# SBUF layout of the main-loop buffers: a further 1 KiB per partition in the reused region

A Trainium2 kernel in raw Bass, reviewed for correctness before it was run.

## The reference

~~~python
import numpy as np
import jax
import jax.numpy as jnp
def _softmax(x, axis=-1):
    return jax.nn.softmax(x, axis=axis)
def _gelu(x):
    return jax.nn.gelu(x, approximate=True)
def _silu(x):
    return jax.nn.silu(x)
def _sigmoid(x):
    return jax.nn.sigmoid(x)
def _layernorm(x, axis=-1, eps=1e-05):
    m = jnp.mean(x, axis=axis, keepdims=True)
    v = jnp.var(x, axis=axis, keepdims=True)
    return (x - m) / jnp.sqrt(v + eps)
def _scatter_add(tgt, idx, src, axis=0):
    return tgt.at[idx].add(src)
def _segment_sum(src, seg, n):
    return jax.ops.segment_sum(src, seg, n)
kernel_name = 'mk_xattn_seq_d1_seqx_r2_ce3723'
def setup_inputs(seed: int=0):
    np.random.seed(seed)
    _w = jnp.asarray
    def _rec_inputs():
        import jax
        import jax.numpy as jnp
        _rk = jax.random.key(seed)
        x = -0.000296 + 1 * jax.random.normal(jax.random.fold_in(_rk, 1), (2, 2048, 640), jnp.float32)
        _lenS = 2048 - jax.random.randint(jax.random.fold_in(_rk, 7), (2,), 0, max(1, 2048 // 4) + 1, jnp.int32)
        _lenS2 = 154 - jax.random.randint(jax.random.fold_in(_rk, 8), (2,), 0, max(1, 154 // 4) + 1, jnp.int32)
        _ctx_2048P = jax.random.normal(jax.random.fold_in(_rk, 11), (2, 16, 1024), jnp.float32)
        _ctx_2048c = jax.random.dirichlet(jax.random.fold_in(_rk, 511), 0.3 * jnp.ones((16,), jnp.float32), (2, 154))
        _ctx_2048t = jnp.einsum('bsk,bkd->bsd', _ctx_2048c, _ctx_2048P)
        _ctx_2048t = _ctx_2048t * jax.lax.rsqrt(jnp.mean(jnp.square(_ctx_2048t)) + 1e-12) * 0.953939
        ctx_2048 = 0.00118529 + 0.99962 * (_ctx_2048t + 0.3 * jax.random.normal(jax.random.fold_in(_rk, 611), (2, 154, 1024), jnp.float32))
        fside_Bx4x4_0 = jax.random.uniform(jax.random.fold_in(_rk, 12), (2, 4, 4), jnp.float32, 0.0, 0.981965)
        return (x, ctx_2048, fside_Bx4x4_0)
    x, ctx_2048, fside_Bx4x4_0 = _rec_inputs()
    def _L0_xattn_setup():
        import jax, jax.numpy as jnp
        import numpy as np
        HEADS = 20
        NUM_IP_TOKENS = 4
        NUM_DUMMY_TOKENS = 4
        IP_SCALE = 1.0
        ASPECT_RATIO = 1.0
        NEG = -10000.0
        def _grid_hw(seq_len, aspect_ratio):
            width = int((seq_len / aspect_ratio) ** 0.5)
            height = seq_len // width
            while width * height != seq_len:
                if width * height < seq_len:
                    width += 1
                else:
                    width -= 1
                height = seq_len // width
            return (height, width)
        def _sdpa(q, k, v, mask=None):
            dh = q.shape[-1]
            scores = jnp.einsum('bhqd,bhkd->bhqk', q, k) / jnp.sqrt(jnp.asarray(dh, q.dtype))
            if mask is not None:
                scores = scores + mask
            probs = jax.nn.softmax(scores, axis=-1)
            return jnp.einsum('bhqk,bhkd->bhqd', probs, v)
        def _split_heads(x, heads):
            b, l, d = x.shape
            return x.reshape(b, l, heads, d // heads).transpose(0, 2, 1, 3)
        def _merge_heads(x):
            b, h, l, dh = x.shape
            return x.transpose(0, 2, 1, 3).reshape(b, l, h * dh)
        def _ip_mask(bbox, batch_size, seq_len, dtype):
            M = bbox.shape[1]
            height, width = _grid_hw(seq_len, ASPECT_RATIO)
            x = jnp.linspace(0.0, 1.0, width, dtype=dtype)
            y = jnp.linspace(0.0, 1.0, height, dtype=dtype)
            yg, xg = jnp.meshgrid(y, x, indexing='ij')
            xg = xg.reshape(-1)
            yg = yg.reshape(-1)
            x1, y1, x2, y2 = (bbox[..., 0:1], bbox[..., 1:2], bbox[..., 2:3], bbox[..., 3:4])
            inside = (xg >= x1) & (xg <= x2) & (yg >= y1) & (yg <= y2)
            ip_mask = jnp.where(inside, 0.0, NEG).astype(dtype)
            ip_mask = jnp.transpose(ip_mask, (0, 2, 1))[:, None]
            ip_mask = jnp.repeat(ip_mask, NUM_IP_TOKENS // M, axis=-1)
            dummy = jnp.where(jnp.any(inside, axis=1), NEG, 0.0).astype(dtype)
            dummy = jnp.repeat(dummy[:, None, :, None], NUM_DUMMY_TOKENS, axis=-1)
            return jnp.concatenate([dummy, ip_mask], axis=-1)
        key = jax.random.key(seed)
        ks = jax.random.split(key, 12)
        B, S, D, C = (4, 2048, 640, 1024)
        text_len, M = (77, 4)
        hidden_states = jax.random.normal(ks[0], (B, S, D), jnp.float32)
        encoder_hidden_states = jax.random.normal(ks[1], (B, text_len + NUM_IP_TOKENS + NUM_DUMMY_TOKENS, C), jnp.float32)
        p1 = jax.random.uniform(ks[2], (B, M, 2), jnp.float32)
        p2 = jax.random.uniform(ks[3], (B, M, 2), jnp.float32)
        bbox = jnp.concatenate([jnp.minimum(p1, p2), jnp.maximum(p1, p2)], axis=-1)
        s = 0.02
        w_q = jax.random.normal(ks[4], (D, D), jnp.float32) * s
        w_k = jax.random.normal(ks[5], (C, D), jnp.float32) * s
        w_v = jax.random.normal(ks[6], (C, D), jnp.float32) * s
        w_k_ip = jax.random.normal(ks[7], (C, D), jnp.float32) * s
        w_v_ip = jax.random.normal(ks[8], (C, D), jnp.float32) * s
        w_out = jax.random.normal(ks[9], (D, D), jnp.float32) * s
        b_out = jnp.zeros((D,), jnp.float32)
        return {'hidden_states': hidden_states, 'encoder_hidden_states': encoder_hidden_states, 'bbox': bbox, 'w_q': w_q, 'w_k': w_k, 'w_v': w_v, 'w_k_ip': w_k_ip, 'w_v_ip': w_v_ip, 'w_out': w_out, 'b_out': b_out}
    _L0_xattn_all = _L0_xattn_setup()
    _L0_xattn_in = {k: v for k, v in _L0_xattn_all.items() if k in ('w_q', 'w_k', 'w_v', 'w_k_ip', 'w_v_ip', 'w_out', 'b_out')}
    del _L0_xattn_all
    return {'x': x, 'ctx_2048': ctx_2048, 'fside_Bx4x4_0': fside_Bx4x4_0, 'L0_xattn_w_q': _L0_xattn_in['w_q'], 'L0_xattn_w_k': _L0_xattn_in['w_k'], 'L0_xattn_w_v': _L0_xattn_in['w_v'], 'L0_xattn_w_k_ip': _L0_xattn_in['w_k_ip'], 'L0_xattn_w_v_ip': _L0_xattn_in['w_v_ip'], 'L0_xattn_w_out': _L0_xattn_in['w_out'], 'L0_xattn_b_out': _L0_xattn_in['b_out']}
def reference(x, ctx_2048, fside_Bx4x4_0, L0_xattn_w_q, L0_xattn_w_k, L0_xattn_w_v, L0_xattn_w_k_ip, L0_xattn_w_v_ip, L0_xattn_w_out, L0_xattn_b_out):
    import jax
    import jax.numpy as jnp
    def _L0_xattn_ref(hidden_states, encoder_hidden_states, bbox, w_q, w_k, w_v, w_k_ip, w_v_ip, w_out, b_out):
        import jax, jax.numpy as jnp
        import numpy as np
        HEADS = 20
        NUM_IP_TOKENS = 4
        NUM_DUMMY_TOKENS = 4
        IP_SCALE = 1.0
        ASPECT_RATIO = 1.0
        NEG = -10000.0
        def _grid_hw(seq_len, aspect_ratio):
            width = int((seq_len / aspect_ratio) ** 0.5)
            height = seq_len // width
            while width * height != seq_len:
                if width * height < seq_len:
                    width += 1
                else:
                    width -= 1
                height = seq_len // width
            return (height, width)
        def _sdpa(q, k, v, mask=None):
            dh = q.shape[-1]
            scores = jnp.einsum('bhqd,bhkd->bhqk', q, k) / jnp.sqrt(jnp.asarray(dh, q.dtype))
            if mask is not None:
                scores = scores + mask
            probs = jax.nn.softmax(scores, axis=-1)
            return jnp.einsum('bhqk,bhkd->bhqd', probs, v)
        def _split_heads(x, heads):
            b, l, d = x.shape
            return x.reshape(b, l, heads, d // heads).transpose(0, 2, 1, 3)
        def _merge_heads(x):
            b, h, l, dh = x.shape
            return x.transpose(0, 2, 1, 3).reshape(b, l, h * dh)
        def _ip_mask(bbox, batch_size, seq_len, dtype):
            M = bbox.shape[1]
            height, width = _grid_hw(seq_len, ASPECT_RATIO)
            x = jnp.linspace(0.0, 1.0, width, dtype=dtype)
            y = jnp.linspace(0.0, 1.0, height, dtype=dtype)
            yg, xg = jnp.meshgrid(y, x, indexing='ij')
            xg = xg.reshape(-1)
            yg = yg.reshape(-1)
            x1, y1, x2, y2 = (bbox[..., 0:1], bbox[..., 1:2], bbox[..., 2:3], bbox[..., 3:4])
            inside = (xg >= x1) & (xg <= x2) & (yg >= y1) & (yg <= y2)
            ip_mask = jnp.where(inside, 0.0, NEG).astype(dtype)
            ip_mask = jnp.transpose(ip_mask, (0, 2, 1))[:, None]
            ip_mask = jnp.repeat(ip_mask, NUM_IP_TOKENS // M, axis=-1)
            dummy = jnp.where(jnp.any(inside, axis=1), NEG, 0.0).astype(dtype)
            dummy = jnp.repeat(dummy[:, None, :, None], NUM_DUMMY_TOKENS, axis=-1)
            return jnp.concatenate([dummy, ip_mask], axis=-1)
        B, S, D = hidden_states.shape
        residual = hidden_states
        end_pos = encoder_hidden_states.shape[1] - (NUM_IP_TOKENS + NUM_DUMMY_TOKENS)
        text = encoder_hidden_states[:, :end_pos]
        ip_h = encoder_hidden_states[:, end_pos:]
        q = _split_heads(hidden_states @ w_q, HEADS)
        k = _split_heads(text @ w_k, HEADS)
        v = _split_heads(text @ w_v, HEADS)
        out_text = _sdpa(q, k, v)
        out_text = _merge_heads(out_text)
        mask_ip = _ip_mask(bbox, B, S, hidden_states.dtype)
        k_ip = _split_heads(ip_h @ w_k_ip, HEADS)
        v_ip = _split_heads(ip_h @ w_v_ip, HEADS)
        out_ip = _merge_heads(_sdpa(q, k_ip, v_ip, mask=mask_ip))
        out = out_text + IP_SCALE * out_ip
        out = out @ w_out + b_out
        out = out + residual
        return out
    x = _L0_xattn_ref(x, ctx_2048, fside_Bx4x4_0, L0_xattn_w_q, L0_xattn_w_k, L0_xattn_w_v, L0_xattn_w_k_ip, L0_xattn_w_v_ip, L0_xattn_w_out, L0_xattn_b_out)
    return x
_drawn_inputs = setup_inputs
def setup_inputs(seed=0):
    import zlib
    import numpy as np
    out = dict(_drawn_inputs(seed))
    spreads = {'L0_xattn_b_out': (0.0, 0.1)}
    factors = {'L0_xattn_w_k': 3.015}
    for name, (base, spread) in spreads.items():
        noise = np.random.default_rng([zlib.crc32(name.encode()), seed]).standard_normal(out[name].shape)
        drawn = base * np.exp(spread * noise) if base else spread * noise
        out[name] = jnp.asarray(drawn.astype(out[name].dtype))
    for name, factor in factors.items():
        out[name] = (out[name] * factor).astype(out[name].dtype)
    return out
~~~

## The kernel before

This version passed the check below.

Parts that the change does not touch are left out, as marked.

~~~python
from contextlib import ExitStack
import numpy as np
import concourse.bass as bass
from concourse import mybir
F32 = mybir.dt.float32
F32R = mybir.dt.float32r
BF16 = mybir.dt.bfloat16
F16 = mybir.dt.float16
ALU = mybir.AluOpType
ACT = mybir.ActivationFunctionType
AX_X = mybir.AxisListType.X
P = 128
BATCHES, SEQ, D = 2, 2048, 640
CTX, CTX_D = 154, 1024
HEADS, DH = 20, 32
IP = 8
DUMMIES = 4
TEXT = CTX - IP
REM = TEXT - P
TAIL = REM + IP
NEG = -10000.0
SCALE = float(np.float32(1.0) / np.sqrt(np.float32(DH)))
KC = D // P
CC = CTX_D // P
GROUPS = HEADS // 4
QB = 256
QT = QB // P
BLOCKS = BATCHES * SEQ // QB
PER_BATCH = BLOCKS // BATCHES
VW = DH + 1
V_PARTS = 3
VB = VW + DH
VALUES = VB + DH
P_SLOTS = 3
HALF = D // 2
ROW_MASK, ROW_MAX = 96, 104
STACK = 120
GRID_W, GRID_H = 64, 32
SET_A, SET_B = (0, 1, 2), (3, 4)
FRONT, BACK, NEXT = "front", "back", "next"
STEPS = [
    (BACK, "AUX", 0), (BACK, "S", 3, 0), (FRONT, "Q", 0), (BACK, "S", 3, 1), (FRONT, "Q", 1), (BACK, "S", 4, 0),
    (BACK, "ST", 0, 0), (BACK, "ST", 0, 1), (BACK, "S", 4, 1), (FRONT, "Q", 2), (BACK, "ST", 0, 2), (BACK, "ST", 1, 0),
    (BACK, "AUX", 1), (BACK, "ST", 1, 1), (FRONT, "Q", 3), (BACK, "PV", 0, 0), (BACK, "ST", 1, 2), (BACK, "ST", 2, 0),
    (BACK, "PV", 0, 1), (BACK, "ST", 2, 1), (BACK, "PV", 1, 0), (BACK, "ST", 2, 2), (BACK, "ST", 3, 0),
    (BACK, "PV", 1, 1), (BACK, "ST", 3, 1), (BACK, "PV", 2, 0), (BACK, "ST", 3, 2), (BACK, "PV", 2, 1),
    (BACK, "ST", 4, 0), (FRONT, "Q", 4), (BACK, "ST", 4, 1), (BACK, "ST", 4, 2), (BACK, "PV", 3, 0), (BACK, "PV", 3, 1),
    (NEXT, "X", 0), (BACK, "PV", 4, 0), (BACK, "PV", 4, 1), (FRONT, "S", 0, 0), (BACK, "AT", 0, 0), (BACK, "AT", 0, 1),
    (NEXT, "X", 1), (NEXT, "X", 2), (FRONT, "S", 0, 1), (BACK, "AT", 1, 0), (BACK, "AT", 1, 1), (BACK, "O", 0, 0),
    (FRONT, "S", 1, 0), (BACK, "O", 0, 1), (FRONT, "S", 1, 1), (BACK, "O", 1, 0), (FRONT, "S", 2, 0), (FRONT, "S", 2, 1),
    (BACK, "O", 1, 1),
]
X_CHUNKS = ((0, 2), (2, 4), (4, 5))
NX = len(X_CHUNKS)
AT_CHUNKS = ((0, 4), (4, 5))
V_UNITS = [(keys, c0, c1) for keys in ("ip", "rest", "batch 0", "batch 1") for c0, c1 in ((0, 512), (512, D))]
V_PLACES = {("X", 0): (0, 1), ("S", 1, 0): (2, 3), ("S", 2, 0): (4, 5), None: (6, 7)}
W_O_PLACE = ("S", 2, 0)
COUNTS = {0: (0, 3), 1: (3, 4), 3: (4, 7), 4: (7, 8)}
GENERAL = {"X": 1, "AUX": 1, "Q": 1}
SCORES = {"S": 2}
def uses(stage, table):
    return sum(table.get(s[1], 0) for s in STEPS if s[0] == stage)
GEN_F, GEN_B, GEN_N = (uses(stage, GENERAL) for stage in (FRONT, BACK, NEXT))
SC_F, SC_B = uses(FRONT, SCORES), uses(BACK, SCORES)
GEN_ALL = GEN_F + GEN_B + GEN_N
class Iteration:
    def __init__(self, t, stages, front_batch, back_batch):
        self.t, self.stages = t, stages
        self.front, self.back, self.next = (stage in stages for stage in (FRONT, BACK, NEXT))
        self.batch = {FRONT: front_batch, BACK: back_batch, NEXT: None}
        if isinstance(t, int) and t == 0:
            self.gen0, self.sc0 = GEN_N, 0
        else:
            self.gen0, self.sc0 = t * GEN_ALL + (GEN_N - GEN_B), t * (SC_F + SC_B) - SC_B
            if isinstance(t, int) and t == BLOCKS:
                self.gen0 -= GEN_N
        self.parity = (self.gen0 if isinstance(t, int) else GEN_N - GEN_B) % 2
    def steps(self, late=None):
        gen = sc = 0
        steps = []
        for stage, kind, *args in STEPS:
            if stage in self.stages:
                steps.append((stage, kind, args, gen, sc))
                gen += GENERAL.get(kind, 0)
                sc += SCORES.get(kind, 0)
        if late:
            places = [i + 0.5 + late[1] if step[1] == late[0] else i for i, step in enumerate(steps)]
            steps = [steps[i] for i in sorted(range(len(steps)), key=lambda i: places[i])]
        return steps
    def gen_after(self, kind, *args, use=0):
        for _, k, a, gen, _ in self.steps():
            if k == kind and tuple(a) == args:
                return self.gen0 + gen + use + 1
def iterations(engine, body):
    body(Iteration(0, (FRONT, NEXT), 0, 0))
    with engine.Fori(1, PER_BATCH) as t:
        body(Iteration(t, (FRONT, BACK, NEXT), 0, 0))
    body(Iteration(PER_BATCH, (FRONT, BACK, NEXT), 1, 0))
    with engine.Fori(PER_BATCH + 1, BLOCKS - 1) as t:
        body(Iteration(t, (FRONT, BACK, NEXT), 1, 1))
    body(Iteration(BLOCKS - 1, (FRONT, BACK), 1, 1))
    body(Iteration(BLOCKS, (BACK,), 1, 1))
def attention_kernel(nc, x, ctx, boxes, wq, wk, wv, wk_ip, wv_ip, wo, b_out,
                     c_ident, c_grid, c_rows, c_ones, c_pick, out):
    x_rows = x.rearrange("b s d -> (b s) d")
    out_rows = out.rearrange("b s d -> (b s) d")
    mask_dram = nc.dram_tensor("mask_scratch", (IP, BATCHES * SEQ), F32, kind="Internal").ap()
    with ExitStack() as stack:
        def sb(name, shape, dt=F32, where=stack):
            return where.enter_context(nc.sbuf_tensor(name, shape, dt))
        def sem(name):
            return stack.enter_context(nc.semaphore(name))
        ident = sb("ident", [P, P])
        with ExitStack() as setup:
            wq_raw, wo_raw = sb("wq_raw", [P, KC, D], where=setup), sb("wo_raw", [P, 2 * KC, D], where=setup)
        wq_lo = sb("wq_lo", [P, KC, D], F32R)
        wo_both = sb("wo_both", [P, 2 * KC, D], F32R)
        wo_hi, wo_lo = wo_both[:, 0:KC, :], wo_both[:, KC:2 * KC, :]
        wq_hi = sb("wq_hi", [P, KC, D], F32R)
        k_stack = [sb(f"k_stack{b}", [P, HEADS, CTX], F32R) for b in range(BATCHES)]
        k_tail = [sb(f"k_tail{b}", [P, HEADS, P], F32R) for b in range(BATCHES)]
        v_main = [sb(f"v_main{b}", [P, HEADS, VALUES], BF16) for b in range(BATCHES)]
        v_tail = [sb(f"v_tail{b}", [P, GROUPS, 8 * VW]) for b in range(BATCHES)]
        max_cols = [80, 16 * len(SET_B)]
        max_parts = [sb("max_parts_a", [P, QT, max_cols[0]], F32R), sb("max_parts_b", [P, QT, max_cols[1]], F32R)]
        neg_max = sb("neg_max", [P, QT, GROUPS, 8])
        x_in = sb("x_in", [P, QT, D])
        with ExitStack() as setup:
            ctx_main = sb("ctx_main", [P, BATCHES, CTX_D], where=setup)
            ctx_rest = sb("ctx_rest", [P, CTX_D], where=setup)
            mask = sb("mask", [IP, SEQ], where=setup)
            w_k_ip = sb("w_k_ip", [P, CC, D], where=setup)
            w_kv = sb("w_kv", [P, CC, D], where=setup)
            ctx_t = sb("ctx_t", [P, CC, BATCHES * CTX], where=setup)
            rest_t = sb("rest_t", [P, CC, BATCHES * TAIL], where=setup)
            small = sb("small", [16, 256], where=setup)
            pick = sb("pick", [16, BATCHES * IP], BF16, setup)
            with ExitStack() as first:
                row_raw = sb("row_raw", [STACK - ROW_MASK, 4 * CTX], where=first)
                row_consts = sb("row_consts", [STACK - ROW_MASK, 4 * CTX], F32R, first)
            v_rest = sb("v_rest", [BATCHES * REM, D], where=setup)
            v_rest_ip = sb("v_rest_ip", [BATCHES * IP, D], where=setup)
            v_left = sb("v_left", [P, 512], where=setup)
        w_v_ip = wo_raw[:, 0:CC, :]
        inside = wo_raw[0:9, CC:2 * KC, :].bitcast(BF16).rearrange("p a b -> p (a b)")[:, 0:SEQ]
        k_hi, k_lo = (k_tail[i][:].rearrange("p h k -> p (h k)")[:, 0:GROUPS * BATCHES * CTX]
                      .rearrange("p (g b k) -> p g b k", g=GROUPS, b=BATCHES) for i in range(2))
        xt_hi, xt_lo = sb("xt_hi", [P, KC, QB], F32R), sb("xt_lo", [P, KC, QB], F32R)
        q_hi, q_lo = sb("q_hi", [P, GROUPS, QB], F32R), sb("q_lo", [P, GROUPS, QB], F32R)
        q_stack = sb("q_stack", [P, HEADS, QB], F32R)
        aux_rows = [sb("aux_a", [16 * len(SET_A), QB], F32R), sb("aux_b", [16 * len(SET_B), QB], F32R)]
        p_lo = sb("p_lo", [P, P_SLOTS, 4, QB], F16)
        with ExitStack() as turns:
            at_hi_0, at_lo_0 = (sb(f"at_{part}_0", [P, QT, 4 * P], F32R, turns) for part in ("hi", "lo"))
            at_hi_1, at_lo_1 = (sb(f"at_{part}_1", [P, QT, P], F32R, turns) for part in ("hi", "lo"))
            at_hi, at_lo = (at_hi_0, at_hi_1), (at_lo_0, at_lo_1)
        p_whole = sb("p_whole", [P, 2, 2, QB])
        p_hi = sb("p_hi", [P, P_SLOTS, 4, QB], F16)
        p_tail = sb("p_tail", [P, P_SLOTS, QB])
        inv_den = sb("inv_den", [P, QT, 8])
        o_parts = sb("o_parts", [P, QT, 12, DH])
        attn = sb("attn", [P, QT, D])
        bias = sb("bias", [P, D])
        x_res = sb("x_res", [P, QT, D])
        out_sb = sb("out_sb", [P, QT, D])
        psum = stack.enter_context(nc.psum_tensor("psum", [P, 8 * 512], F32))
        bank = [psum[:, 512 * i:512 * (i + 1)] for i in range(8)]
        general, scores, product, scores_t = bank[0:2], bank[2:4], bank[4:6], bank[6:8]
        product_1 = [psum[:, 512 * (4 + qt):512 * (4 + qt) + 8 * VB].rearrange("p (e d) -> p e d", d=VB)[:, :, 0:VW]
                     for qt in range(QT)]
        product_2 = [bank[4 + qt][:, 0:4 * VB].rearrange("p (e d) -> p e d", d=VB)[:, :, VW:VB] for qt in range(QT)]
        s_ident, s_ctx, s_grid, s_rows = sem("ident_in"), sem("ctx_in"), sem("grid_in"), sem("stack_rows_in")
        s_ones_row = sem("ones_row_filled")
        s_row_raw, s_row_consts = sem("row_consts_in"), sem("row_consts_ready")
        s_wk = [sem(f"wk_in{g}") for g in range(GROUPS)]
        s_wv, s_wv_ip, s_wq, s_wo = sem("wv_in"), sem("wv_ip_in"), sem("wq_in"), sem("wo_in")
        s_ones, s_bias, s_fill, s_ktail_zero = sem("ones_in"), sem("bias_in"), sem("filled"), sem("k_tail_zero")
        s_ctx_tr, s_ctx_t, s_ctx_t_act = sem("ctx_transposed"), sem("ctx_t_ready"), sem("ctx_t_ready_act")
        s_kp, s_khi, s_klo = sem("k_product"), sem("k_hi_ready"), sem("k_lo_ready")
        s_kst = [sem(f"k_stack{b}_in") for b in range(BATCHES)]
        s_vp, s_vc, s_vt, s_ktail = sem("v_product"), sem("v_copied"), sem("v_tail_in"), sem("k_tail_ready")
        s_vsplit = sem("v_split")
        s_wsplit_hi, s_wsplit = sem("w_hi_ready"), sem("w_lo_ready")
        s_msk, s_cnt, s_mval = sem("mask_chain"), sem("mask_counts"), sem("mask_values")
        x_loaded, xt_ready, xh_done = sem("x_loaded"), sem("x_transposed"), sem("xt_hi_ready")
        gen_freed = sem("general_bank_freed")
        q_ready, qh_done = sem("q_product"), sem("q_hi_ready")
        stack_in = [sem("stack_a_in"), sem("stack_b_in")]
        s_ready, s_freed = sem("scores_ready"), sem("maxima_taken")
        split_hi, split_done = sem("max_hi_ready"), [sem("max_a_split"), sem("max_b_split")]
        aux_ready, aux_in = sem("maxima_transposed"), [sem("aux_a_in"), sem("aux_b_in")]
        norm_first = sem("first_part_normalised")
        p_split, att_half = sem("p_lo_ready"), sem("attn_half_ready")
        st_ready, exp_done = sem("scores_t_ready"), sem("exp_done")
        pv_ready, recip_done, norm_done, att_done = sem("pv_ready"), sem("recip_done"), sem("normalised"), sem("attn_ready")
        at_ready, ah_done, al_done = ([sem(f"{name}_{u}") for u in range(2)]
                                      for name in ("attn_transposed", "at_hi_ready", "at_lo_ready"))
        o_ready, out_done = sem("out_product"), sem("out_ready")
        stored = sem("dram_stored")
        xr_loaded, xr_ready = sem("x_res_loaded"), sem("x_res_biased")
        STACK_PARTS = ((0, "hi"), (32, "lo"), (64, "hi"))
        K_PARTS = ((0, k_hi), (32, k_hi), (64, k_lo))
        N_STACK_DMAS = 4 * len(STACK_PARTS) + 1
        def k_bank(g):
            return bank[5 + g % 3]
        def v_bank(n):
            return bank[4 + n % 4]
        def column_group(w, g):
            return w.rearrange("(c p) n -> p c n", p=P)[:, :, P * g:P * (g + 1)]
        block = stack.enter_context(nc.Block())
        @block.sync
        def _(sp):
            sp.dma_start(ctx_main[:], ctx[:, 0:P, :].rearrange("b p c -> p b c")).then_inc(s_ctx, 16)
            sp.dma_start(ident[:], c_ident).then_inc(s_ident, 16)
            for b in range(BATCHES):
                sp.dma_start(ctx_rest[REM * b:REM * (b + 1), :], ctx[b, P:TEXT, :]).then_inc(s_ctx, 16)
                o = BATCHES * REM + IP * b
                sp.dma_start(ctx_rest[o:o + IP, :], ctx[b, TEXT:CTX, :]).then_inc(s_ctx, 16)
            sp.dma_start(small[0:8, 0:4], boxes.rearrange("b m c -> (b m) c")).then_inc(s_grid, 16)
            sp.dma_start(small[0:8, 8:8 + GRID_W + GRID_H], c_grid).then_inc(s_grid, 16)
            sp.dma_start(small[0:9, 128:128 + BATCHES * IP], c_pick).then_inc(s_grid, 16)
            sp.dma_start(row_raw[:], c_rows).then_inc(s_row_raw, 16)
            for g in range(GROUPS):
                cols = slice(P * g, P * (g + 1))
                sp.dma_start(w_kv[:, :, cols], column_group(wk, g)).then_inc(s_wk[g], 16)
                sp.dma_start(w_k_ip[:, :, cols], column_group(wk_ip, g)).then_inc(s_wk[g], 16)
            sp.dma_start(wq_raw[:], wq.rearrange("(c p) n -> p c n", p=P)).then_inc(s_wq, 16)
            sp.dma_start(x_in[:], x_rows[0:QB, :].rearrange("(a p) d -> p a d", p=P)).then_inc(x_loaded, 16)
            sp.wait_ge(s_row_consts, 1)
            for b in range(BATCHES):
                sp.dma_start(k_stack[b][ROW_MASK:STACK, :, :].bitcast(F32).rearrange("p (g j) k -> p g (j k)", j=4),
                             row_consts[:].bitcast(F32).unsqueeze(1).to_broadcast([STACK - ROW_MASK, GROUPS, 4 * CTX])
                             ).then_inc(s_rows, 16)
                sp.dma_start(v_tail[b][:], c_ones.unsqueeze(1).to_broadcast([P, GROUPS, 8 * VW])).then_inc(s_ones, 16)
            for g in range(GROUPS):
                sp.wait_ge(s_kp, g + 1)
                sp.dma_start(w_kv[:, :, P * g:P * (g + 1)], column_group(wv, g)).then_inc(s_wv, 16)
                if g in (1, 4):
                    b = 0 if g == 1 else 1
                    sp.wait_ge(s_mval, 4 * (b + 1))
                    sp.dma_start(mask_dram[:, b * SEQ:(b + 1) * SEQ], mask[:]).then_inc(stored, 16)
            sp.dma_start(w_v_ip, wv_ip.rearrange("(c p) n -> p c n", p=P)).then_inc(s_wv_ip, 16)
            def keys_to_stack(b):
                for row, src in K_PARTS:
                    for j in range(4):
                        sp.dma_start(k_stack[b][row:row + DH, j:HEADS:4, :].bitcast(F32),
                                     src[DH * j:DH * (j + 1), :, b, :].bitcast(F32)).then_inc(s_kst[b], 16)
            def rest_of_setup():
                sp.wait_ge(s_vp, 2)
                sp.dma_start(wo_raw[:, KC:2 * KC, :], wo.rearrange("(c p) n -> p c n", p=P)).then_inc(s_wo, 16)
                keys_to_stack(1)
                sp.wait_ge(s_ones, 16 * BATCHES)
                sp.wait_ge(s_vc, 4)
                for b in range(BATCHES):
                    for j in range(4):
                        r = 32 * j
                        sp.dma_start(v_tail[b][r:r + REM, :, VW * j:VW * j + DH],
                                     v_rest[REM * b:REM * (b + 1), :].rearrange("p (g j d) -> p g j d", j=4, d=DH)[:, :, j, :]
                                     ).then_inc(s_vt, 16)
                        sp.dma_start(v_tail[b][r + REM:r + TAIL, :, VW * (4 + j):VW * (4 + j) + DH],
                                     v_rest_ip[IP * b:IP * (b + 1), :].rearrange("p (g j d) -> p g j d", j=4, d=DH)[:, :, j, :]
                                     ).then_inc(s_vt, 16)
                sp.wait_ge(s_vp, len(V_UNITS))
                sp.dma_start(bias[:], b_out.rearrange("(a n) -> a n", a=1).to_broadcast([P, D])).then_inc(s_bias, 16)
            def body(it):
                t = it.t
                for n, groups in enumerate((SET_A, SET_B)):
                    if it.back:
                        sp.wait_ge(gen_freed, it.gen_after("AUX", n))
                        for i, g in enumerate(groups):
                            src = aux_rows[n][16 * i:16 * (i + 1), :].bitcast(F32).unsqueeze(1).to_broadcast([16, 4, QB])
                            sp.dma_start(q_stack[ROW_MAX:STACK, 4 * g:4 * g + 4, :].bitcast(F32), src
                                         ).then_inc(aux_in[n], 16)
                    if n == 0 and it.next:
                        sp.wait_ge(xt_ready, t * NX + NX)
                        sp.dma_start(x_in[:], x_rows[bass.ds(t * QB + QB, QB), :].rearrange("(a p) d -> p a d", p=P)
                                     ).then_inc(x_loaded, 16)
                if it.back:
                    sp.wait_ge(stored, t * 16 * QT)
                    sp.dma_start(x_res[:], x_rows[bass.ds(t * QB - QB, QB), :].rearrange("(a p) d -> p a d", p=P)
                                 ).then_inc(xr_loaded, 16)
                if not it.back:
                    sp.wait_ge(s_klo, 2 * GROUPS)
                    keys_to_stack(0)
                for n, groups in enumerate((SET_A, SET_B)):
                    g0, g1 = groups[0], groups[-1] + 1
                    if it.front:
                        sp.wait_ge(gen_freed, it.gen_after("Q", g1 - 1))
                        if it.back:
                            sp.wait_ge(st_ready, 15 * t - 15 + 3 * g1)
                        for row, part in STACK_PARTS:
                            src = q_hi if part == "hi" else q_lo
                            for j in range(4):
                                sp.dma_start(q_stack[row:row + DH, 4 * g0 + j:4 * g1:4, :].bitcast(F32),
                                             src[DH * j:DH * (j + 1), g0:g1, :].bitcast(F32)).then_inc(stack_in[n], 16)
                        src = mask_dram[:, bass.ds(t * QB, QB)].unsqueeze(1).to_broadcast([IP, 4 * len(groups), QB])
                        sp.dma_start(q_stack[ROW_MASK:ROW_MAX, 4 * g0:4 * g1, :].bitcast(F32), src
                                     ).then_inc(stack_in[n], 16)
                if not it.back:
                    rest_of_setup()
                if it.back:
                    for qt in range(QT):
                        sp.wait_ge(out_done, t * 4 - 4 + 2 * qt + 2)
                        sp.dma_start(out_rows[bass.ds(t * QB - QB + qt * P, P), :], out_sb[:, qt, :]).then_inc(stored, 16)
            iterations(sp, body)
            sp.wait_ge(stored, 16 * (BATCHES + QT * BLOCKS))
        @block.gpsimd
        def _(pool):
            nc.gpsimd.memset(inside, 1.0).then_inc(s_ones_row, 1)
            nc.gpsimd.memset(max_parts[0][:].bitcast(mybir.dt.uint32), 0).then_inc(s_fill, 1)
            for b in range(BATCHES):
                nc.gpsimd.memset(v_main[b][:, :, DH:VW], 1.0).then_inc(s_fill, 1)
            for b in range(BATCHES):
                pool.wait_ge(s_kst[b], 16 * 12)
            for b in range(BATCHES):
                nc.gpsimd.memset(k_tail[b][:].bitcast(mybir.dt.uint32), 0).then_inc(s_ktail_zero, 1)
            pool.wait_ge(s_wsplit_hi, 2)
            nc.gpsimd.tensor_tensor(wo_lo, wo_raw[:, KC:2 * KC, :], wo_hi.bitcast(F32), ALU.subtract).then_inc(s_wsplit, 1)
            pool.wait_ge(s_bias, 16)
            def body(it):
                t = it.t
                for stage, kind, args, gen, sc in it.steps():
                    if kind == "PV":
                        g, qt = args
                        pool.wait_ge(norm_first, t * 10 - 10 + 2 * g + qt + 1)
                        cols = attn[:, qt, P * g:P * (g + 1)].rearrange("p (h d) -> p h d", d=DH)
                        nc.gpsimd.tensor_tensor(cols, o_parts[:, qt, 0:4, :], o_parts[:, qt, 4:8, :], ALU.add
                                                ).then_inc(att_half, 1)
                        pool.wait_ge(att_half, t * 10 - 10 + 2 * g + qt + 1)
                        pool.wait_ge(norm_done, t * 10 - 10 + 2 * g + qt + 1)
                        nc.gpsimd.tensor_tensor(cols, cols, o_parts[:, qt, 8:12, :], ALU.add).then_inc(att_done, 1)
                        if (g, qt) == (GROUPS - 1, QT - 1):
                            pool.wait_ge(xr_loaded, t * 16)
                            nc.gpsimd.tensor_tensor(x_res[:], x_res[:], bias[:].unsqueeze(1).to_broadcast([P, QT, D]),
                                                    ALU.add).then_inc(xr_ready, 1)
            iterations(pool, body)
        @block.scalar
        def _(act):
            for b in range(BATCHES):
                act.wait_ge(s_ctx_tr, 2 * b + 1)
                nc.scalar.activation(ctx_t[:, 0:4, b * TEXT:b * TEXT + P],
                                     bank[2 * b][:].rearrange("p (c k) -> p c k", c=4), ACT.Copy).then_inc(s_ctx_t_act, 1)
            for g in range(GROUPS):
                act.wait_ge(s_kp, g + 1)
                ps = k_bank(g)
                nc.scalar.activation(k_hi[:, g, :, 0:TEXT],
                                     ps[:, 0:BATCHES * TEXT].rearrange("p (b k) -> p b k", b=BATCHES),
                                     ACT.Copy, scale=SCALE).then_inc(s_khi, 1)
                nc.scalar.activation(k_hi[:, g, :, TEXT:CTX],
                                     ps[:, BATCHES * TEXT:BATCHES * CTX].rearrange("p (b k) -> p b k", b=BATCHES),
                                     ACT.Copy, scale=SCALE).then_inc(s_khi, 1)
                if g == 3:
                    act.wait_ge(s_wq, 16)
                    nc.scalar.activation(wq_hi[:], wq_raw[:], ACT.Copy).then_inc(s_wsplit_hi, 1)
            def copy_values(units):
                for n in units:
                    keys, c0, c1 = V_UNITS[n]
                    act.wait_ge(s_vp, n + 1)
                    src = v_bank(n)[:, 0:c1 - c0]
                    if keys in ("ip", "rest"):
# ... lines 362 to 779 left out
_INS = ["x", "ctx_2048", "fside_Bx4x4_0", "L0_xattn_w_q", "L0_xattn_w_k", "L0_xattn_w_v",
# ... lines 781 to 803 left out
def kernel(**inputs):
# ... lines 805 to 809 left out
    args = [nc.dram_tensor(name, a.shape, mybir.dt.from_np(a.dtype), kind="ExternalInput").ap()
            for name, a in arrays.items()]
    out = nc.dram_tensor("out_0", (BATCHES, SEQ, D), F32, kind="ExternalOutput").ap()
# ... lines 813 to 816 left out
~~~

## The change

The change reserves one more SBUF tensor, `extra`, of 256 fp32 values per partition, among the main-loop buffers after `p_tail`. No instruction shown uses it, so the dataflow, the semaphores and the schedule stay as they were. The buffers allocated after it move up by 1024 bytes, within the space left in the partition.

~~~diff
--- before.py
+++ after.py
@@ -157,8 +157,9 @@
             at_hi, at_lo = (at_hi_0, at_hi_1), (at_lo_0, at_lo_1)
         p_whole = sb("p_whole", [P, 2, 2, QB])
         p_hi = sb("p_hi", [P, P_SLOTS, 4, QB], F16)
         p_tail = sb("p_tail", [P, P_SLOTS, QB])
+        extra = sb("extra", [P, 256])
         inv_den = sb("inv_den", [P, QT, 8])
         o_parts = sb("o_parts", [P, QT, 12, DH])
         attn = sb("attn", [P, QT, D])
         bias = sb("bias", [P, D])
~~~

## The check

The check is the build for the chip, then a run in the instruction-level simulator with its race detector on. The run must end, and the outputs must be finite and agree with the reference within bounds. The ways it can end:

A. it passes
B. a data race: two accesses to the same memory (SBUF, PSUM or DRAM) that nothing orders, a PSUM bank conflict among them
C. a semaphore race: a wait that different increments can meet, or an increment or clear that is not ordered with a wait and can change what the wait sees
D. deadlock or hang: instructions wait on each other for ever, whether the build finds the cycle, the simulator stops, or the run times out
E. NaN or inf turns up in an output or on the way
F. wrong values: finite, but they differ from the reference by more than the check allows
G. a read of memory that was never written or still holds another tile's data, or an access out of bounds
H. the build refuses the kernel: no space, an operand or instruction that the hardware rules do not allow, or a check of the builder such as low-precision accumulation
I. the chip stops the program with an error

## The review, before the run

No instruction changes, so every count and wait keeps its value. Addresses are what change. Buffers on the `setup` stacks are released and later tensors are laid over them, so each overlay behind `extra` has to be redone.

**Layout, bytes per partition.** This assumes allocation in stack order. The exact fit of `p_whole` plus `p_hi` (10240) on the four `at_*` tensors, and of `q_stack` on `w_k_ip`, supports that.
- Counting sizes alone, everything through `x_in` ends at 121488, where both the setup set and the main-loop set begin.
- Setup: `w_kv` 162448–182928, `ctx_t` to 192784, `rest_t` to 194448, `small` to 195472, `pick` to 195504. After `first` is released come `v_rest` 195504–198064, `v_rest_ip` to 200624 and `v_left` to 202672.
- Main loop before: `p_tail` ends at 183952, `inv_den` 184016, `o_parts` 187088, `attn` 192208, `bias` 194768, `x_res` 199888, `out_sb` 205008.
- Main loop after: `attn` 188112–193232, `bias` 193232–195792, `x_res` to 200912, `out_sb` to 206032.

**Space.** The Trainium skill's SBUF page gives about 208 KiB usable (212992 bytes). 206032 fits.

**`bias`, the place that deserves the least trust.** Before, it ended 736 bytes below `v_rest` and lay on the end of `ctx_t`, on `rest_t` and on the start of `small`. `sp.wait_ge(s_vp, len(V_UNITS))` covers the matmul reads of the first two. Now it covers `v_rest` bytes 195504–195791, which is columns 0–71 on partitions 0–35.

Within `rest_of_setup`, the SP engine waits `s_vc` for 4 and issues eight DMAs that read `v_rest[REM * b:REM * (b + 1), :]` into `v_tail`, each with `.then_inc(s_vt, 16)`. It then waits `s_vp` for 8 and issues `sp.dma_start(bias[:], ...)`.
- The j=0 reads take columns 0–31, j=1 takes 32–63, and j=2 takes 64–95. Six of the eight reads therefore touch the new overlap.
- Nothing visible makes SP wait on `s_vt` before the bias write.
- `s_vp` counts value products on the tensor engine. Units 6 and 7 are batch 1's main keys and need no `v_tail`, so reaching 8 does not imply that the DMA reads finished.
- Issuing both from SP is no substitute. The skill's DMA page states that nothing orders DMAs across the 16 engines and that completion semaphores are the ordering to use. The kernel follows that elsewhere, as in `sp.wait_ge(s_ones, 16 * BATCHES)` before it writes `v_tail`.

This is an unordered write after read. A bias that lands early would also put wrong values into `v_tail`, but the detector should object first.

**Other moved buffers.**
- `bias` on `small`, `pick` and old `row_raw`: the mask and row-constant work is covered by SP's earlier waits on `s_mval` and `s_row_consts`.
- `attn` on the first 448 bytes of `rest_t`: first written by Pool during block 1's PV steps, after all the value products. Safe.
- `inv_den` and `o_parts`: still wholly on `ctx_t`, written only after PV products. Safe.
- `x_res` on `v_rest`, `v_rest_ip` and now 288 bytes of `v_left`: its first load follows `sp.wait_ge(xt_ready, t * NX + NX)` at t=1. SP has by then also passed `sp.wait_ge(gen_freed, it.gen_after("AUX", n))` for block 1's two `AUX` steps. This gives a transitive order, assuming the tensor engine waits for `s_vt` and the value split before those `AUX` steps.
- `out_sb` on `v_left`: written after block 1's O product. Safe.
- `extra` covers part of `ctx_t` but is never accessed, so it causes no uninitialised read.

**Semaphores, PSUM and numerics.** `s_vt`, `s_vp`, `s_bias` and `stored` keep their counts. PSUM banks, dtypes and access shapes are untouched. No new cycle of waits appears.

**Remaining doubt.** The tensor engine's code is left out. A wait on `s_vt` ahead of units 6 or 7 would close the race, but nothing in those units calls for one.

Chances: A 9%, B 83%, C 1%, D 1%, E 0.5%, F 2%, G 1%, H 2%, I 0.5%.

Forecast: B

## The result

The version failed with a data race.

~~~text
RaceCondition: Single-core race (core 0)
WRITE(bias) without proper synchronization with prior op READ(v_rest) that updates v_tail_in to 16, but this WRITE only waited on v_tail_in >= 0. Both are SDMA packets (numbered per (queue, engine) ring, over the whole run, in the order their producers registered them): prior is packets on HWDGE queue of SP (qSPDynamicHW) engines 0,1,2,3,4,5,6,7,8 (#86 on engine 0); current is packets on HWDGE queue of SP (qSPDynamicHW) engines 0,1,2,3,4,5,6,7,8,9,10,11,12,13,14,15 (#102 on engine 0): the two DMAs spray these bytes over their engines differently (or the simulator does not know which engine mov [cut]
Prior Instruction I-153 :  SP DMACopy wait:S[v_copied]>=4 out=[dt.float32@v_tail0_set:[[1320, 18], [264, 5], [1, 32]]] in=[dt.float32@v_rest_set:[[640, 18], [128, 5], [1, 32]]] queue=qSPDynamicHW mode=Copy oob_is_err=True cce_op=AluOpType.bypass single_packet=False ant_dge_precooked=False  update:S[v_tail_in]+=16
Current Instruction I-170 :  SP DMACopy wait:S[v_product]>=8 out=[dt.float32@bias_set:[[640, 128], [1, 640]]] in=[dt.float32@in_L0_xattn_b_out_set:[[0, 128], [1, 640]]] queue=qSPDynamicHW mode=Copy oob_is_err=True cce_op=AluOpType.bypass single_packet=False ant_dge_precooked=True  update:S[bias_in]+=16
~~~

## The repair

A later version passed the same check. Against the failing version:

~~~diff
--- before.py
+++ after.py
@@ -152,25 +152,25 @@
         aux_rows = [sb("aux_a", [16 * len(SET_A), QB], F32R), sb("aux_b", [16 * len(SET_B), QB], F32R)]
         p_lo = sb("p_lo", [P, P_SLOTS, 4, QB], F16)
         with ExitStack() as turns:
             at_hi_0, at_lo_0 = (sb(f"at_{part}_0", [P, QT, 4 * P], F32R, turns) for part in ("hi", "lo"))
             at_hi_1, at_lo_1 = (sb(f"at_{part}_1", [P, QT, P], F32R, turns) for part in ("hi", "lo"))
             at_hi, at_lo = (at_hi_0, at_hi_1), (at_lo_0, at_lo_1)
         p_whole = sb("p_whole", [P, 2, 2, QB])
         p_hi = sb("p_hi", [P, P_SLOTS, 4, QB], F16)
         p_tail = sb("p_tail", [P, P_SLOTS, QB])
-        extra = sb("extra", [P, 256])
         inv_den = sb("inv_den", [P, QT, 8])
         o_parts = sb("o_parts", [P, QT, 12, DH])
         attn = sb("attn", [P, QT, D])
         bias = sb("bias", [P, D])
         x_res = sb("x_res", [P, QT, D])
         out_sb = sb("out_sb", [P, QT, D])
+        extra = sb("extra", [P, 512])
         psum = stack.enter_context(nc.psum_tensor("psum", [P, 8 * 512], F32))
         bank = [psum[:, 512 * i:512 * (i + 1)] for i in range(8)]
         general, scores, product, scores_t = bank[0:2], bank[2:4], bank[4:6], bank[6:8]
         product_1 = [psum[:, 512 * (4 + qt):512 * (4 + qt) + 8 * VB].rearrange("p (e d) -> p e d", d=VB)[:, :, 0:VW]
                      for qt in range(QT)]
         product_2 = [bank[4 + qt][:, 0:4 * VB].rearrange("p (e d) -> p e d", d=VB)[:, :, VW:VB] for qt in range(QT)]
         s_ident, s_ctx, s_grid, s_rows = sem("ident_in"), sem("ctx_in"), sem("grid_in"), sem("stack_rows_in")
         s_ones_row = sem("ones_row_filled")
         s_row_raw, s_row_consts = sem("row_consts_in"), sem("row_consts_ready")
~~~

## Which parts matter

Each of these was run through the same check:

- only the part of the repair at lines 161 to 161 (from `extra = sb("extra", [P, 256])`) of the failing version: passed the check
- only the part of the repair at lines 168 to 168 (from `psum = stack.enter_context(nc.psum_tensor("psum", [P, 8 * 512], F32))`) of the failing version: was refused by the build ("ValueError: Tensor name 'extra' already used (TensorDebugInfo(tensor_name='extra', format='NC', shape=VecI64([128, 256]))) /   line 815, in kernel: attention_kernel(nc, *args, out) /   line 168, in attention_kernel: extra = sb("extra", [P, 512])")

## Why

**The fault.** The added line `extra = sb("extra", [P, 256])` is never accessed. It takes 1024 bytes per partition ahead of `inv_den`, `o_parts`, `attn` and `bias`, so `bias` moves onto a setup buffer that DMAs may still be reading.

**The arithmetic.** This assumes allocation in stack order, with released setup space reused. The tool names the pair of buffers that this layout predicts.
- Counting sizes alone, `v_rest` occupies bytes 195504–198064.
- `bias` occupied 192208–194768 before the change, 736 bytes short of `v_rest`.
- After the change it occupies 193232–195792, so 288 bytes overlap. These are columns 0–71 of `v_rest`, on its 36 partitions.

**The order of events.** Both parties are DMAs that SP issues in `rest_of_setup`.
- After `sp.wait_ge(s_vc, 4)`, SP issues sixteen DMAs into `v_tail`, each with `.then_inc(s_vt, 16)`. Eight of them read `v_rest`. Those with j = 0, 1 and 2 start at columns 0, 32 and 64, so six touch the overlap.
- `sp.wait_ge(s_vp, len(V_UNITS))` follows, a wait for 8 value products. It does not count the DMA reads.
- Then `sp.dma_start(bias[:], ...)` writes all 128 partitions.

**The message.** The prior read takes 18 partitions from column 0 of `v_rest` into `v_tail0` and brings `v_tail_in` to 16. That is the first of the sixteen: b = 0, j = 0. The current write is the bias load. On engine 0's ring it is packet #102 against #86, sixteen later, which fits one packet from each `v_tail` DMA. The detector finds that the write "only waited on v_tail_in >= 0", so no chain of waits from the read's completion reaches the write. The read uses engines 0 to 8 and the write engines 0 to 15, so sharing a queue does not order the two.

**The repair.** Removing the line after `p_tail` is the cure. With that part alone the version passed, since it puts `bias` back at 192208, clear of `v_rest`. The other part, `extra = sb("extra", [P, 512])` after `out_sb`, has no part in the cure. Alone it was refused because the name `extra` is already used. In the full repair it merely places the tensor behind every buffer that matters, at 205008–207056 by the same count.

The cure is real for this conflict, because the two DMAs no longer share bytes, and no check was silenced. It does leave SP without a wait on `s_vt` between the `v_rest` reads and the bias load. By this layout, more than 736 bytes added in the same place would put `bias` on `v_rest`, or on `v_rest_ip`, which the other eight of the sixteen DMAs read. A cure for this pair that does not depend on addresses would be `sp.wait_ge(s_vt, 16 * 16)` before the bias DMA, sixteen increments of 16 (not run).

**Not settled.** The message is cut, and one race is reported. The runs do not show whether the other moved buffers, such as `attn` on `rest_t` or `x_res` on `v_left`, are also ordered in the failing layout.

## On a chip

It could do harm: the Trainium skill's page "DMA: Bandwidth & Descriptors" states that nothing orders DMAs across the 16 engines, and here the read is spread over nine engines and the write over sixteen. A bias row that landed before a read of `v_rest` would put bias numbers into `v_tail` for heads 0, 1 and part of head 2, giving finite wrong outputs without an error. How often that would happen is not shown, and the DMAs and the `s_vp` wait between the two may often leave enough time.

## The review in hindsight

The review named the fault and chose the right letter. The deciding step was to redo the byte layout for a line that no instruction uses. It found `bias` at 193232–195792, covering "`v_rest` bytes 195504–195791", and then asked what orders the bias load after the reads of `v_rest`.

It also refused two stand-ins for order. It noted that `s_vp` counts value products, with units 6 and 7 needing no `v_tail`, and that issue from one engine is not order. The tool's "only waited on v_tail_in >= 0" confirms both, and settles its open doubt about a wait on `s_vt` in the code left out.

Its count of six conflicting reads goes beyond the run, which names only the first. Its verdicts on the other new overlaps are untested by the runs, and the one on `x_res` rests on stated assumptions about the tensor engine's waits.

## What to carry to other kernels

When a change adds or resizes a buffer in a layout that reuses released space, recompute the addresses of every buffer after it, even if nothing accesses the new one. For each new overlap, find the waits that order every access of the old buffer before the first access of the new one. For a DMA that writes over bytes an earlier DMA reads, look for a wait, direct or through a chain, that starts from that DMA's completion semaphore: issue on the same queue does not stand for it when the two DMAs spray these bytes over their engines differently, nor does a count of compute work, such as matmuls, that did not itself wait for it. Space free at the end of the layout is the safer place to grow, because nothing else moves.
